# A change to a kernel

A Trainium2 kernel in raw Bass. Each change is traced through the code before it is run; then its result is given, and at the end why.

## The inputs

From the reference program:

~~~python
kernel_name = 'mk_seq_postln_d1_jaxref_r4_e7b352'
~~~

The reference program's inputs, by name, type and shape:

~~~text
L0_attn_x: float32 [1, 4096, 256]
L0_attn_time_decay: float32 [256]
L0_attn_time_first: float32 [256]
L0_attn_time_mix_k: float32 [1, 1, 256]
L0_attn_time_mix_v: float32 [1, 1, 256]
L0_attn_time_mix_r: float32 [1, 1, 256]
L0_attn_Wk: float32 [256, 256]
L0_attn_Wv: float32 [256, 256]
L0_attn_Wr: float32 [256, 256]
L0_attn_Wo: float32 [256, 256]
L0_ffn_w_gate: int32 [768, 256]
L0_ffn_w_up: int32 [768, 256]
L0_ffn_w_down: int32 [256, 768]
~~~

## The kernel

This version passes the check below. Parts that the changes do not touch are left out, as marked.

~~~python
import concourse.bass as bass
from concourse import mybir
from contextlib import ExitStack
def rwkv_swiglu_kernel(nc: bass.Bass, xT: bass.AP, x: bass.AP, params: bass.AP, wk: bass.AP, wv: bass.AP,
                       wr: bass.AP, wo: bass.AP, wg: bass.AP, wu: bass.AP, wd: bass.AP, out: bass.AP):
    f32 = mybir.dt.float32
    f32r = mybir.dt.float32r
    i32 = mybir.dt.int32
    ALU = mybir.AluOpType
    ACT = mybir.ActivationFunctionType
    P = 128
    T, C = x.shape
    H = wd.shape[0]
    N = 512
    NC = T // N + 1
    CH = C // P
    NT = N // P
    NM = H // P
    NP = NM - 2
    NH = 3
    SCALE = 1.0 / 127.0
    EPS = 1e-5
    EXACT = 4096.0
    START = -1e38
    DECAY, FIRST, MIX = 0, 1, 2
    K, V, R = range(3)
    IN_NEW, IN_OLD, OUT = range(3)
    NW = 3
    CAP = 30.0
    xT_v = xT.rearrange("(h p) t -> p h t", p=P)
    x_v = x.rearrange("(n p) c -> p n c", p=P)
    out_v = out.rearrange("(n p) c -> p n c", p=P)
    ctx = ExitStack()
    with ctx:
        def sb(name, shape, dt=f32):
            return ctx.enter_context(nc.sbuf_tensor(name, shape, dt))
        def ps(name, shape):
            return ctx.enter_context(nc.psum_tensor(name, shape, f32))
        def sem(name):
            return ctx.enter_context(nc.semaphore(name))
        xt = sb("xt", [P, CH, N + 1])
        xt0 = sb("xt0", [P, CH, N // 2 + 1])
        xrow = sb("xrow", [P, NT, C])
# ... lines 44 to 46 left out
        eps = sb("eps", [P, 1])
# ... lines 48 to 50 left out
        woT = sb("woT", [P, CH, C])
# ... lines 52 to 56 left out
        wd_r = sb("wd_r", [P, NM, C], f32r)
        wg_f = wg_i[:, :, :].bitcast(f32)
        wu_f = wu_i[:, :, :].bitcast(f32)
        wd_f = wd_i[:, :, :].bitcast(f32)
# ... lines 61 to 66 left out
        ident = sb("ident", [P, P])
# ... lines 68 to 77 left out
        rwkv = sb("rwkv", [P, CH, N])
        res1 = sb("res1", [P, NT, C])
        stats1 = sb("stats1", [P, NT, 6])
        mv1 = sb("mv1", [P, NT, 2])
        lnv1 = sb("lnv1", [P, NT])
        rstd1 = sb("rstd1", [P, NT])
        shift1 = sb("shift1", [P, NT])
        x1 = sb("x1", [P, NT, C])
        x1_last = xt0[:, :, 0:C]
        res2_last = mix[:, 1, K, :, 0:C]
        y_last = mix[:, 1, V, :, 0:C]
        x1hi = sb("x1hi", [P, CH, N], f32r)
        x1lo = sb("x1lo", [P, CH, N], f32r)
        act = sb("act", [P, 2, N])
        hid = sb("hid", [P, NH, N])
        dx0 = act[:, 0, :].rearrange("p (h n) -> p h n", h=CH)
        mix0 = hid[:, :, :].rearrange("p i (h n) -> p i h n", h=CH)
        hhi = sb("hhi", [P, NM, N], f32r)
        hlo = sb("hlo", [P, NM, N], f32r)
        res2 = sb("res2", [P, NT, C])
        stats2 = sb("stats2", [P, NT, 6])
        mv2 = sb("mv2", [P, NT, 2])
        lnv2 = sb("lnv2", [P, NT])
        rstd2 = sb("rstd2", [P, NT])
        shift2 = sb("shift2", [P, NT])
        y = sb("y", [P, NT, C])
        bank_a = ps("bank_a", [P, 2, N])
        bank_b = ps("bank_b", [P, 2, N])
        bank_c = ps("bank_c", [P, 2, N])
        bank_d = ps("bank_d", [P, 2, N])
        attn = bank_b[:, :, :].rearrange("p b (n c) -> p (b n) c", c=C)
        ffn = bank_a[:, :, :].rearrange("p b (n c) -> p (b n) c", c=C)
        par_in = sem("par_in")
        wk_in = sem("wk_in")
        wv_in = sem("wv_in")
        wr_in = sem("wr_in")
        wo_in = sem("wo_in")
        wg_in = sem("wg_in")
# ... lines 116 to 119 left out
        xrow_in = sem("xrow_in")
        stored = sem("stored")
# ... lines 122 to 166 left out
        attn_ready = sem("attn_ready")
        res1_ready = sem("res1_ready")
        stats1_ready = sem("stats1_ready")
        mv1_ready = sem("mv1_ready")
        lnv1_ready = sem("lnv1_ready")
        rstd1_ready = sem("rstd1_ready")
        shift1_ready = sem("shift1_ready")
        x1_ready = sem("x1_ready")
        x1T_ready = sem("x1T_ready")
# ... lines 176 to 180 left out
        hid_ready = sem("hid_ready")
        hhi_ready = sem("hhi_ready")
        hlo_ready = sem("hlo_ready")
        hlo_last_ready = sem("hlo_last_ready")
        ffn_ready = sem("ffn_ready")
        res2_ready = sem("res2_ready")
        stats2_ready = sem("stats2_ready")
        mv2_ready = sem("mv2_ready")
        lnv2_ready = sem("lnv2_ready")
        rstd2_ready = sem("rstd2_ready")
        shift2_ready = sem("shift2_ready")
        y_ready = sem("y_ready")
        y_last_ready = sem("y_last_ready")
        block = ctx.enter_context(nc.Block())
        def first(c):
            return isinstance(c, int) and c == 0
        def last(c):
            return isinstance(c, int) and c == NC - 1
        def steps(c):
            return N // 2 if isinstance(c, int) and c in (0, NC - 1) else N
        def start(c):
            return 0 if first(c) else c * N - N // 2
        def x1_of(c):
            return x1_last if last(c) else x1
        def gate_bank(c):
            return bank_c if last(c) else bank_a
        def up_bank(c):
            return bank_d if last(c) else bank_b
        def halved(c):
            return N // steps(c)
        def place(c, i):
            return (1, 0, 2)[i] if isinstance(c, int) and c == 2 else i
        @block.sync
        def _(sp):
            def rows(c):
                return bass.ds(0 if first(c) else c * NT - NT // 2, steps(c) // P)
            def load_xt(c):
                if isinstance(c, int) and c == 2:
                    sp.wait_ge(last_steps_done, 1)
                elif not (isinstance(c, int) and c == 1):
                    sp.wait_ge(mixed, (c - 2) * (3 * CH))
                sp.dma_start(xt[:, :, 0:steps(c) + 1],
                             xT_v[:, :, bass.ds(start(c), steps(c) + 1)]).then_inc(xt_in, 16)
            def load_xrow(c):
                if not first(c):
                    sp.wait_ge(res1_ready, c * 2)
                sp.dma_start(xrow[:, 0:steps(c) // P, :],
                             x_v[:, rows(c), :]).then_inc(xrow_in, 16)
            def store(c):
                sp.wait_ge(y_ready, c * NT + NT)
                sp.dma_start(out_v[:, rows(c), :], y[:, 0:steps(c) // P, :]).then_inc(stored, 16)
            def store_half(c, b):
                sp.wait_ge(y_ready, c * NT + 2 * b + 2)
                sp.dma_start(out_v[:, bass.ds(c * NT - NT // 2 + 2 * b, 2), :],
                             y[:, 2 * b:2 * b + 2, :]).then_inc(stored, 16)
            def store_last():
                c = NC - 1
                sp.wait_ge(y_last_ready, steps(c) // P)
                sp.dma_start(out_v[:, rows(c), :], y_last[:, :, :]).then_inc(stored, 16)
            sp.dma_start(xt0[:, :, :], xT_v[:, :, 0:steps(0) + 1]).then_inc(xt0_in, 16)
            sp.dma_start(wkT[:, :, :], wk.rearrange("(h p) d -> p h d", p=P)).then_inc(wk_in, 16)
            load_xt(1)
            sp.dma_start(wg_i[:, :, :], wg.rearrange("(h p) n -> p h n", p=P)).then_inc(wg_in, 16)
            sp.dma_start(wu_i[:, :, :], wu.rearrange("(h p) n -> p h n", p=P)).then_inc(wu_in, 16)
            sp.dma_start(wd_i[:, :, :], wd.rearrange("(m p) c -> p m c", p=P)).then_inc(wd_in, 16)
            sp.dma_start(woT[:, :, :], wo.rearrange("(h p) d -> p h d", p=P)).then_inc(wo_in, 16)
            load_xrow(0)
            load_xt(2)
            load_xrow(1)
            load_xt(3)
            load_xrow(2)
            load_xt(4)
            def store_and_loads(j):
                store(j - 2)
                load_xrow(j + 1)
                load_xt(j + 3)
            store_and_loads(2)
            with sp.Fori(3, NC - 4) as j:
                store_and_loads(j)
            store_and_loads(NC - 4)
            store(NC - 5)
            load_xrow(NC - 2)
            store(NC - 4)
            load_xrow(NC - 1)
            store(NC - 3)
            store_half(NC - 2, 0)
            store_half(NC - 2, 1)
            store_last()
            sp.wait_ge(stored, 16 * (NC + 1))
        @block.gpsimd
        def _(pool):
            def diff(c, h):
                if h == 0:
                    pool.wait_ge(xt_in, c * 16)
                n = steps(c)
                nc.gpsimd.tensor_tensor(dx[:, h, 0:n], xt[:, h, 1:n + 1], xt[:, h, 0:n],
                                        ALU.subtract).then_inc(dx_ready, 1)
            def mixing(c, s, i, h):
                pool.wait_ge(dx_scaled, (c - 1) * (3 * CH) + (place(c, i) * CH + h + 1))
                n = steps(c)
                nc.gpsimd.tensor_tensor(mix[:, s, i, h, 0:n], mix[:, s, i, h, 0:n], xt[:, h, 0:n],
                                        ALU.add).then_inc(mixed, 1)
            def den_sum(c, h):
                pool.wait_ge(bb_ready, c * CH + (h + 1))
                pool.wait_ge(wts_ready, c * (NW * CH) + (NW * h + NW))
                pool.wait_ge(rwkv_ready, c)
                n = steps(c)
                nc.gpsimd.tensor_tensor(den[:, h, 0:n], wts[:, OUT, h, 0:n], state[:, 1, h, 0:n],
                                        ALU.add).then_inc(den_ready, 1)
            def out_arg(c, h):
                pool.wait_ge(gap_ready, c * CH + (h + 1))
                n = steps(c)
                nc.gpsimd.tensor_scalar(wts[:, OUT, h, 0:n], gap[:, h, 0:n], par[:, FIRST, h:h + 1], CAP, ALU.add,
                                        ALU.min).then_inc(out_arg_ready, 1)
            def carry_max(c):
                pool.wait_ge(gap_ready, (c - 1) * CH + CH)
                n = steps(c - 1)
                nc.gpsimd.tensor_copy(pmax[:, :, 0:1], pmax[:, :, n:n + 1]).then_inc(pmax_carried, 1)
            def carry_state(c):
                pool.wait_ge(num_ready_dve, c)
                n = steps(c - 1)
                nc.gpsimd.tensor_copy(state[:, :, :, 0:1], state[:, :, :, n:n + 1]).then_inc(state_carried, 1)
            def low_part(c, m):
                pool.wait_ge(hhi_ready, c * NM + (m + 1))
                if not first(c):
                    pool.wait_ge(ffn_ready, c * 2)
                n = steps(c)
                nc.gpsimd.tensor_tensor(hlo[:, m, 0:n], hid[:, m % NH, 0:n], hhi[:, m, 0:n].bitcast(f32),
                                        ALU.subtract).then_inc(hlo_ready, 1)
            def mix_chunk(c, s, which=range(3)):
                for i in which:
                    for h in range(CH):
                        mixing(c, s, i, h)
            def diffs(c):
                for h in range(CH):
                    diff(c, h)
# ... lines 317 to 381 left out
        def _(sc):
            def weight(c, i, h):
                if i == OUT:
                    sc.wait_ge(out_arg_ready, c * CH + (h + 1))
                else:
                    sc.wait_ge(args_ready, c * (2 * CH) + (h * 2 + i + 1))
                n = steps(c)
                nc.scalar.activation(wts[:, i, h, 0:n], wts[:, i, h, 0:n], ACT.Exp,
                                     scale=-1.0 if i == IN_OLD else 1.0).then_inc(wts_ready, 1)
            def scale_dx(c, s, i, h):
                sc.wait_ge(dx_ready, (c - 1) * CH + (h + 1))
                if not (isinstance(c, int) and c < 3):
                    sc.wait_ge([k_ready, v_ready, r_ready][i], (c - 1) * CH)
                n = steps(c)
                nc.scalar.activation(mix[:, s, i, h, 0:n], dx[:, h, 0:n], ACT.Copy,
                                     scale=par[:, MIX + i, h:h + 1]).then_inc(dx_scaled, 1)
            def scale_chunk(c, s, which=range(3)):
                for i in which:
                    for h in range(CH):
                        scale_dx(c, s, i, h)
            def norm1(c):
                if last(c):
                    return
                sc.wait_ge(shift1_ready, c + 1)
                sc.wait_ge(x1T_ready, c * CH)
                sc.wait_ge(res2_ready, c * 2)
                for q in range(steps(c) // P):
                    nc.scalar.activation(x1_of(c)[:, q, :], res1[:, q, :], ACT.Identity, bias=shift1[:, q:q + 1],
                                         scale=rstd1[:, q:q + 1]).then_inc(x1_ready, halved(c))
            def norm2(c, rows):
                if 0 in rows:
                    sc.wait_ge(shift2_ready, c + 1)
                    if not first(c):
                        sc.wait_ge(stored, c * 16)
                for q in rows:
                    nc.scalar.activation(y[:, q, :], res2[:, q, :], ACT.Identity, bias=shift2[:, q:q + 1],
                                         scale=rstd2[:, q:q + 1]).then_inc(y_ready, halved(c))
            def log_den(c):
                sc.wait_ge(den_ready, c * CH + CH)
                n = steps(c)
                nc.scalar.activation(den[:, :, 0:n], den[:, :, 0:n], ACT.Ln, scale=2.0).then_inc(ln_ready, 1)
            def reciprocal(c):
                sc.wait_ge(ln_ready, c + 1)
                n = steps(c)
                nc.scalar.activation(den[:, :, 0:n], den[:, :, 0:n], ACT.Exp, scale=-1.0).then_inc(rec_ready, 1)
            def receptance(c):
                sc.wait_ge(r_ready, c * CH + CH)
                if not first(c):
                    sc.wait_ge(gated, c)
                n = steps(c)
                nc.scalar.activation(recv[:, :, 0:n], bank_c[:, :, 0:n], ACT.Tanh, scale=0.5).then_inc(recv_ready, 1)
            def rstd(c, mv, lnv, rs, mv_ready, lnv_ready, rstd_ready):
                sc.wait_ge(mv_ready, c * NT + NT)
                nt = steps(c) // P
                nc.scalar.activation(lnv[:, 0:nt], mv[:, 0:nt, 1], ACT.Ln, bias=eps[:, 0:1]).then_inc(lnv_ready, 1)
                sc.wait_ge(lnv_ready, c + 1)
                nc.scalar.activation(rs[:, 0:nt], lnv[:, 0:nt], ACT.Exp, scale=-0.5).then_inc(rstd_ready, 1)
            def x1_high(c, h):
                sc.wait_ge(x1T_ready, c * CH + (h + 1))
                if not first(c):
                    sc.wait_ge(up_ready, c * NM)
                n = steps(c)
                nc.scalar.activation(x1hi[:, h, 0:n], bank_b[:, h, 0:n], ACT.Copy).then_inc(x1hi_ready, 1)
            def silu(c, m):
                sc.wait_ge(gate_ready, c * NM + (m + 1))
                if not (first(c) and m < 2):
                    sc.wait_ge(hid_ready, c * NM + (m - 1))
                n = steps(c)
                nc.scalar.activation(act[:, m % 2, 0:n], gate_bank(c)[:, m % 2, 0:n], ACT.Silu,
                                     scale=SCALE).then_inc(act_ready, 1)
            def hid_high(c, m):
                sc.wait_ge(hid_ready, c * NM + (m + 1))
                if not first(c):
                    sc.wait_ge(ffn_ready, c * 2)
                n = steps(c)
                nc.scalar.activation(hhi[:, m, 0:n], hid[:, m % NH, 0:n], ACT.Copy).then_inc(hhi_ready, 1)
            def round_(j, s, ahead, nxt):
                sc.preload_act_table_set("silu_and_others")
# ... lines 460 to 476 left out
                reciprocal(j)
                if last(j):
                    hid_high(j - 1, NM - 2)
                    hid_high(j - 1, NM - 1)
                if isinstance(j, int) and j == 1:
                    scale_chunk(2, 0, [K, R])
                if isinstance(j, int) and j == 1:
                    scale_chunk(3, s, [K])
                elif ahead:
                    scale_chunk(j + 2, s)
                first_norm(j, nxt)
            def first_norm(j, nxt):
                rstd(j, mv1, lnv1, rstd1, mv1_ready, lnv1_ready, rstd1_ready)
                norm1(j)
                if not first(j) and not last(j):
                    rstd(j - 1, mv2, lnv2, rstd2, mv2_ready, lnv2_ready, rstd2_ready)
                if nxt:
                    weights(j + 1, 0, range(2))
                x1_high(j, 0)
                x1_high(j, 1)
                if isinstance(j, int) and j == 1:
                    scale_chunk(3, 1, [V, R])
                if nxt:
                    weights(j + 1, 0, [OUT])
                    weights(j + 1, 1)
            def range_check(n, i):
                w_int, w_in, half = ((wg_i, wg_in, 1), (wu_i, wu_in, 1), (wd_i, wd_in, NM // 2))[n]
                sc.wait_ge(w_in, 16)
                if n + i > 0:
                    sc.wait_ge(squares_ready, 2 * n + i)
                w_half = w_int[:, i * half:(i + 1) * half, :].rearrange("p a b -> p (a b)")
                nc.scalar.activation(y[:, :, :].rearrange("p a b -> p (a b)")[:, 0:H], w_half, ACT.Square,
                                     scale=1.0 / EXACT,
                                     accum_out=squares[:, 2 * n + i:2 * n + i + 1]).then_inc(squares_ready, 1)
            def weights(c, h, which=range(NW)):
                for i in which:
                    weight(c, i, h)
# ... lines 514 to 517 left out
            sc.wait_ge(par_in, 16)
            nc.scalar.activation(decay[:, :], par[:, DECAY, :], ACT.Exp).then_inc(decay_exp, 1)
            for h in range(CH):
                sc.wait_ge(dx0_ready, h + 1)
                nc.scalar.activation(mix0[:, R, h, :], dx0[:, h, :], ACT.Copy,
                                     scale=par[:, MIX + R, h:h + 1]).then_inc(r0_scaled, 1)
            weights(0, 0)
            weights(0, 1, range(2))
# ... lines 526 to 543 left out
                round_(j, 1, True, True)
                round_(j + 1, 0, True, True)
            round_(NC - 2, 1, False, True)
            round_(NC - 1, 0, False, False)
            sc.preload_act_table_set("silu_and_others")
            for m in range(NM):
                silu(NC - 1, m)
                if m > 0:
                    hid_high(NC - 1, m - 1)
            hid_high(NC - 1, NM - 1)
            sc.preload_act_table_set("natural_log_exp_and_others")
            rstd(NC - 2, mv2, lnv2, rstd2, mv2_ready, lnv2_ready, rstd2_ready)
            norm2(NC - 2, range(NT))
            rstd(NC - 1, mv2, lnv2, rstd2, mv2_ready, lnv2_ready, rstd2_ready)
        @block.vector
        def _(dve):
            def running_max(c, h):
                dve.wait_ge(k_ready, c * CH + (h + 1))
                if not first(c):
                    dve.wait_ge(pmax_carried, c)
                n = steps(c)
                nc.vector.tensor_tensor_scan(pmax[:, h, 1:n + 1], neg_decay[:, h:h + 1].broadcast_to([P, n]),
                                             bank_a[:, h, 0:n], pmax[:, h, 0:1], ALU.add,
                                             ALU.max).then_inc(pmax_ready, 1)
            def gaps(c, h):
                dve.wait_ge(pmax_ready, c * CH + (h + 1))
                n = steps(c)
                nc.vector.tensor_tensor(gap[:, h, 0:n], bank_a[:, h, 0:n], pmax[:, h, 0:n],
                                        ALU.subtract).then_inc(gap_ready, 1)
            def exp_args(c, h):
                dve.wait_ge(gap_ready, c * CH + (h + 1))
                n = steps(c)
                for i in (IN_NEW, IN_OLD):
                    nc.vector.tensor_scalar(wts[:, i, h, 0:n], gap[:, h, 0:n], decay[:, h:h + 1], 0.0, ALU.add,
                                            ALU.max if i == IN_OLD else ALU.min).then_inc(args_ready, 1)
            def weights_there(c, h):
                dve.wait_ge(wts_ready, c * (NW * CH) + (NW * h + 2))
            def scan_bb(c, h):
                weights_there(c, h)
                if not first(c):
                    dve.wait_ge(state_carried, c)
                n = steps(c)
                nc.vector.tensor_tensor_scan(state[:, 1, h, 1:n + 1], wts[:, IN_OLD, h, 0:n], wts[:, IN_NEW, h, 0:n],
                                             state[:, 1, h, 0:1], ALU.mult, ALU.add).then_inc(bb_ready, 1)
            def new_kv(c, h):
                dve.wait_ge(v_ready, c * CH + (h + 1))
                n = steps(c)
                nc.vector.tensor_tensor(kv[:, h, 0:n], wts[:, IN_NEW, h, 0:n], bank_d[:, h, 0:n],
                                        ALU.mult).then_inc(kv_ready, 1)
            def scan_aa(c, h):
                dve.wait_ge(kv_ready, c * CH + (h + 1))
                n = steps(c)
                nc.vector.tensor_tensor_scan(state[:, 0, h, 1:n + 1], wts[:, IN_OLD, h, 0:n], kv[:, h, 0:n],
                                             state[:, 0, h, 0:1], ALU.mult, ALU.add).then_inc(aa_ready, 1)
            def den_sum(c):
                dve.wait_ge(bb_ready, c * CH + CH)
                dve.wait_ge(wts_ready, c * (NW * CH) + NW * CH)
                if not first(c):
                    dve.wait_ge(rwkv_ready, c)
                n = steps(c)
                nc.vector.tensor_tensor(den[:, :, 0:n], wts[:, OUT, :, 0:n], state[:, 1, :, 0:n],
                                        ALU.add).then_inc(den_ready, CH)
            def num_new(c):
                dve.wait_ge(aa_ready, c * CH + CH)
                dve.wait_ge(wts_ready, c * (NW * CH) + NW * CH)
                n = steps(c)
                nc.vector.tensor_tensor(kv[:, :, 0:n], wts[:, OUT, :, 0:n], bank_d[:, :, 0:n],
                                        ALU.mult).then_inc(num_parts, 1)
            def numerator(c):
                dve.wait_ge(num_parts, c + 1)
                dve.wait_ge(aa_ready, c * CH + CH)
                n = steps(c)
                nc.vector.tensor_tensor(num[:, :, 0:n], kv[:, :, 0:n], state[:, 0, :, 0:n],
                                        ALU.add).then_inc(num_ready_dve, 1)
            def gate_num(c):
                dve.wait_ge(num_ready_dve, c + 1)
                dve.wait_ge(recv_ready, c + 1)
                n = steps(c)
                nc.vector.scalar_tensor_tensor(out=num[:, :, 0:n], in0=recv[:, :, 0:n], scalar=1.0, in1=num[:, :, 0:n],
                                               op0=ALU.add, op1=ALU.mult).then_inc(gated, 1)
            def divide(c):
                dve.wait_ge(gated, c + 1)
                dve.wait_ge(rec_ready, c + 1)
                if not first(c):
                    dve.wait_ge(attn_ready, c * 2)
                n = steps(c)
                nc.vector.tensor_tensor(rwkv[:, :, 0:n], num[:, :, 0:n], den[:, :, 0:n],
                                        ALU.mult).then_inc(rwkv_ready, 1)
            def row_stats(c, res, stats, res_ready, stats_ready, tiles=None):
                for q in tiles or range(steps(c) // P):
                    if q % 2 == 0:
                        dve.wait_ge(res_ready, c * 2 + halved(c) * (q // 2 + 1))
                    nc.vector.bn_stats(stats[:, q, :], res[:, q, :]).then_inc(stats_ready, halved(c))
            def mean_var(c, stats, mv, mv_ready):
                for q in range(steps(c) // P):
                    nc.vector.bn_aggr(mv[:, q, :], stats[:, q, :]).then_inc(mv_ready, halved(c))
            def residual1_stats(c):
                dve.wait_ge(xrow_in, c * 16 + 16)
                if not first(c):
                    dve.wait_ge(x1_ready, c * NT)
                for b in range(2 // halved(c)):
                    dve.wait_ge(attn_ready, c * 2 + halved(c) * (b + 1))
                    nc.vector.tensor_tensor(res1[:, 2 * b:2 * b + 2, :], attn[:, 2 * b:2 * b + 2, :],
                                            xrow[:, 2 * b:2 * b + 2, :], ALU.add).then_inc(res1_ready, halved(c))
                    row_stats(c, res1, stats1, res1_ready, stats1_ready, (2 * b, 2 * b + 1))
            def norm_rows(c, out, res, mv, rs, rstd_ready, ready, count):
                dve.wait_ge(rstd_ready, c + 1)
                for q in range(steps(c) // P):
                    nc.vector.tensor_scalar(out[:, q, :], res[:, q, :], mv[:, q, 0:1], rs[:, q:q + 1],
                                            ALU.subtract, ALU.mult).then_inc(ready, count)
            def shift_rows1(c):
                dve.wait_ge(rstd1_ready, c + 1)
                nt = steps(c) // P
                nc.vector.scalar_tensor_tensor(out=shift1[:, 0:nt], in0=mv1[:, 0:nt, 0], scalar=-1.0, in1=rstd1[:, 0:nt],
                                               op0=ALU.mult, op1=ALU.mult).then_inc(shift1_ready, 1)
            def x1_low(c, h):
                dve.wait_ge(x1hi_ready, c * CH + (h + 1))
                if not first(c):
                    dve.wait_ge(up_ready, c * NM)
                n = steps(c)
                nc.vector.tensor_tensor(x1lo[:, h, 0:n], bank_b[:, h, 0:n], x1hi[:, h, 0:n].bitcast(f32),
                                        ALU.subtract).then_inc(x1lo_ready, 1)
            def product(c, m):
                dve.wait_ge(act_ready, c * NM + (m + 1))
                dve.wait_ge(up_ready, c * NM + (m + 1))
                if m >= NH:
                    dve.wait_ge(hlo_ready, c * NP + (m - NH + 1))
                elif m < NH - (NM - NP) and not first(c):
                    dve.wait_ge(hlo_ready, (c - 1) * NP + (m + NM - NH + 1))
                n = steps(c)
                nc.vector.tensor_tensor(hid[:, m % NH, 0:n], up_bank(c)[:, m % 2, 0:n], act[:, m % 2, 0:n],
                                        ALU.mult).then_inc(hid_ready, 1)
            def low_part(c, m):
                dve.wait_ge(hhi_ready, c * NM + (m + 1))
                if not first(c):
                    dve.wait_ge(ffn_ready, c * 2)
                n = steps(c)
                nc.vector.tensor_tensor(hlo[:, m, 0:n], hid[:, m % NH, 0:n], hhi[:, m, 0:n].bitcast(f32),
                                        ALU.subtract).then_inc(hlo_last_ready, 1)
            def residual2(c, banks=range(2)):
                if not first(c) and not last(c):
                    dve.wait_ge(y_ready, c * NT)
                for b in banks:
                    dve.wait_ge(ffn_ready, c * 2 + halved(c) * (b + 1))
                    nc.vector.scalar_tensor_tensor(out=(res2_last if last(c) else res2)[:, 2 * b:2 * b + 2, :], in0=ffn[:, 2 * b:2 * b + 2, :],
                                                   scalar=SCALE * SCALE, in1=x1_of(c)[:, 2 * b:2 * b + 2, :],
                                                   op0=ALU.mult, op1=ALU.add).then_inc(res2_ready, halved(c))
            def shift_rows2(c):
                dve.wait_ge(rstd2_ready, c + 1)
                nt = steps(c) // P
                nc.vector.scalar_tensor_tensor(out=shift2[:, 0:nt], in0=mv2[:, 0:nt, 0], scalar=-1.0, in1=rstd2[:, 0:nt],
                                               op0=ALU.mult, op1=ALU.mult).then_inc(shift2_ready, 1)
            def round_(j, ffn, nxt):
                def hidden(m):
                    if ffn:
                        product(j - 1, m)
# ... lines 700 to 717 left out
                    divide(j)
                    low_part(j - 1, NM - 2)
                    low_part(j - 1, NM - 1)
                else:
                    hidden(5)
                    gate_num(j)
                    if ffn:
                        low_part(j - 1, NM - 2)
                    if ffn:
                        low_part(j - 1, NM - 1)
                    divide(j)
                if last(j):
                    norm_stats1(j)
                    norm_rows(j, x1_last, res1, mv1, rstd1, rstd1_ready, x1_ready, halved(j))
                    residual2(j - 1, [0])
                    x1_low(j, 0)
                    x1_low(j, 1)
                    residual2(j - 1, [1])
                    return
                if first(j):
                    running_max(1, 0)
                    running_max(1, 1)
                    norm_stats1(0)
                    gaps(1, 0)
                    shift_rows1(0)
                    gaps(1, 1)
# ... lines 744 to 752 left out
                row_stats(j - 1, res2, stats2, res2_ready, stats2_ready)
                dve.wait_ge(stats2_ready, (j - 1) * NT + NT)
                residual1_stats(j)
                dve.wait_ge(stats1_ready, j * NT + NT)
                mean_var(j, stats1, mv1, mv1_ready)
                mean_var(j - 1, stats2, mv2, mv2_ready)
# ... lines 759 to 768 left out
            def range_flag():
                dve.wait_ge(squares_ready, 6)
                nc.vector.tensor_reduce(squares_max[:, :], squares[:, :], mybir.AxisListType.X,
                                        ALU.max).then_inc(squares_max_ready, 1)
                dve.wait_ge(squares_max_ready, 1)
                nc.vector.tensor_scalar(out_of_range[:, :], squares_max[:, :], 1.0, None,
                                        ALU.is_gt).then_inc(out_of_range_ready, 1)
            def wide_flag():
                dve.wait_ge(out_of_range_total, 1)
                nc.vector.tensor_scalar(wide[:, :], bank_a[0:1, 0, 0:1], 1.0, None, ALU.min).then_inc(wide_ready, 1)
            def begin_recurrence(c):
                scan_bb(c, 0)
                new_kv(c, 0)
            def norm_stats1(c):
                residual1_stats(c)
                dve.wait_ge(stats1_ready, c * NT + NT)
                mean_var(c, stats1, mv1, mv1_ready)
# ... lines 786 to 790 left out
            def mix0_step(i, h):
                dve.wait_ge(dx0_ready, h + 1)
                nc.vector.scalar_tensor_tensor(out=mix0[:, i, h, :], in0=dx0[:, h, :],
                                               scalar=par[:, MIX + i, h:h + 1], in1=xt0[:, h, 0:steps(0)],
                                               op0=ALU.mult, op1=ALU.add).then_inc(kv0_mixed, 1)
            dve.wait_ge(xt0_in, 16)
            for h in range(CH):
                nc.vector.tensor_tensor(dx0[:, h, :], xt0[:, h, 1:steps(0) + 1], xt0[:, h, 0:steps(0)],
                                        ALU.subtract).then_inc(dx0_ready, 1)
                if h == 0:
                    dve.wait_ge(par_in, 16)
# ... lines 802 to 804 left out
            dve.wait_ge(decay_exp, 1)
            nc.vector.tensor_scalar(neg_decay[:, :], decay[:, :], -1.0, None, ALU.mult).then_inc(decay_ready, 1)
            dve.wait_ge(consts_ready, 1)
            dve.wait_ge(decay_ready, 1)
# ... lines 809 to 815 left out
            for j in range(3, NC - 2):
                round_(j, True, True)
            round_(NC - 2, True, True)
            round_(NC - 1, True, False)
            for m in range(NM):
                product(NC - 1, m)
                if m in (1, 2, 3, 4):
                    row_stats(NC - 2, res2, stats2, res2_ready, stats2_ready, [m - 1])
            dve.wait_ge(stats2_ready, (NC - 1) * NT)
            mean_var(NC - 2, stats2, mv2, mv2_ready)
            low_part(NC - 1, NM - 2)
            low_part(NC - 1, NM - 1)
            shift_rows2(NC - 2)
            residual2(NC - 1, [0])
            row_stats(NC - 1, res2_last, stats2, res2_ready, stats2_ready)
            dve.wait_ge(stats2_ready, NC * NT)
            mean_var(NC - 1, stats2, mv2, mv2_ready)
            norm_rows(NC - 1, y_last, res2_last, mv2, rstd2, rstd2_ready, y_last_ready, 1)
        @block.tensor
        def _(pe):
            def keep_warm(bank, times):
                for _ in range(times):
                    nc.tensor.matmul(bank[:, 0, 0:C], zeros[:, 0:P], zeros[:, :], start=True, stop=True)
            def project(c, s, i, halves=range(CH)):
                w, bank, ready = ((wkT, bank_a, k_ready), (wvT, bank_d, v_ready), (wrT, bank_c, r_ready))[i]
                if first(c):
                    mixed0 = r0_mixed if i == R else kv0_mixed
                    before = 0 if i == R else i * CH
                    pe.wait_ge(mixed0, before + 1)
                else:
                    pe.wait_ge(mixed, (c - 2) * (3 * CH) + (place(c, i) + 1) * CH)
                n = steps(c)
                mixed_x = mix0 if first(c) else mix[:, s]
                if not first(c):
                    if i == K:
                        pe.wait_ge(gap_ready, c * CH)
                        if not (isinstance(c, int) and c < 2):
                            pe.wait_ge(res2_ready, (c - 1) * 2)
                    elif i == V:
                        pe.wait_ge(num_parts, c)
                for d in halves:
                    if i == R and not first(c):
                        pe.wait_ge(recv_ready, c)
                    for h in range(CH):
                        if first(c) and d == 0 and h > 0:
                            pe.wait_ge(mixed0, before + h + 1)
                        mm = nc.tensor.matmul(bank[:, d, 0:n], w[:, h, d * P:(d + 1) * P], mixed_x[:, i, h, 0:n],
                                              start=(h == 0), stop=(h == CH - 1))
                    mm.then_inc(ready, 1)
            def project_last_step(i, halves=range(CH)):
                w, bank = ((wkT, bank_a), (wvT, bank_d), (wrT, bank_c))[i]
# ... lines 867 to 877 left out
                if i == V and halves[-1] == CH - 1:
                    mm.then_inc(last_steps_done, 1)
            def project_change(i):
                w, bank, ready = ((wkT, bank_a, k_ready), (wvT, bank_d, v_ready), (wrT, bank_c, r_ready))[i]
                for d in range(CH):
                    for h in range(CH):
                        pe.wait_ge(dx_scaled, i * CH + h + 1)
                        mm = nc.tensor.matmul(bank[:, d, :], w[:, h, d * P:(d + 1) * P], mix[:, 1, i, h, :],
                                              start=False, stop=(h == CH - 1))
                    mm.then_inc(ready, 1)
            def attention_out(c):
                pe.wait_ge(rwkv_ready, c + 1)
                if not first(c):
                    pe.wait_ge(hid_ready, c * NM)
                for q in range(steps(c) // P):
                    for h in range(CH):
                        mm = nc.tensor.matmul(attn[:, q, :], rwkv[:, h, q * P:(q + 1) * P], woT[:, h, :],
                                              start=(h == 0), stop=(h == CH - 1))
                    if q % 2 == 1:
                        mm.then_inc(attn_ready, halved(c))
            def transpose_x1(c):
                pe.wait_ge(x1_ready, c * NT + NT)
                for h in range(CH):
                    for q in range(steps(c) // P):
                        mm = nc.tensor.transpose(bank_b[:, h, q * P:(q + 1) * P], x1_of(c)[:, q, h * P:(h + 1) * P],
                                                 ident[:, :])
                    mm.then_inc(x1T_ready, 1)
            def gate_up(c, tiles, full):
                if 0 in tiles:
                    if first(c):
                        pe.wait_ge(gap_ready, 2 * CH)
                    elif not last(c):
                        pe.wait_ge(gap_ready, c * CH + 2 * CH)
                for m in tiles:
                    for w, bank, ready in ((wg_f if full else wg_r, gate_bank(c), gate_ready),
                                           (wu_f if full else wu_r, up_bank(c), up_ready)):
                        if not (first(c) and m < 2):
                            pe.wait_ge(act_ready if ready is gate_ready else hid_ready, c * NM + (m - 1))
                        for part, part_ready in ((x1hi, x1hi_ready), (x1lo, x1lo_ready)):
                            for h in range(CH):
# ... lines 918 to 922 left out
                                mm = nc.tensor.matmul(bank[:, m % 2, 0:steps(c)], w[:, h, m * P:(m + 1) * P], xp,
                                                      start=(h == 0 and part is x1hi),
                                                      stop=(h == CH - 1 and part is x1lo))
                        mm.then_inc(ready, 1)
            def down(c, tiles, full):
                w = wd_f if full else wd_r
                if 0 in tiles:
                    if last(c):
                        pe.wait_ge(res2_ready, c * 2)
                    else:
                        pe.wait_ge(act_ready, c * NM + NM)
                for m in tiles:
                    pe.wait_ge(hhi_ready, c * NM + (m + 1))
                    if m < NP:
                        pe.wait_ge(hlo_ready, c * NP + (m + 1))
                    else:
                        pe.wait_ge(hlo_last_ready, c * (NM - NP) + (m - NP + 1))
                    for q in range(steps(c) // P):
                        for part in (hhi, hlo):
                            hp = part[:, m, q * P:(q + 1) * P]
                            mm = nc.tensor.matmul(ffn[:, q, :], hp.bitcast(f32) if full else hp, w[:, m, :],
                                                  start=(m == 0 and q % 2 == 0 and part is hhi),
                                                  stop=(m == NM - 1 and part is hlo), skip_group_check=True)
                        if m == NM - 1 and q % 2 == 1:
                            mm.then_inc(ffn_ready, halved(c))
            def ffn_products(j, full):
                if full:
                    pe.wait_ge(ffn_w_f32_ready, 3)
                gate_up(j - 1, range(2), full)
                gate_up(j - 1, range(2, NM), full)
                if last(j):
                    down(j - 1, range(NM // 2), full)
                    attention_out(j)
                    down(j - 1, range(NM // 2, NM), full)
                elif isinstance(j, int) and j == 1:
                    down(0, range(3), full)
                    project(2, 0, V)
                    down(0, range(3, NM), full)
                else:
                    down(j - 1, range(NM), full)
            def round_(j, s, ffn, nxt, full=False):
                if ffn:
                    ffn_products(j, full)
                if first(j):
                    project_last_step(K)
                    project_change(K)
                    project_last_step(R)
# ... lines 970 to 976 left out
                if nxt and not first(j):
                    project(j + 1, s, K)
                    if not (isinstance(j, int) and j == 1):
                        project(j + 1, s, V)
                if last(j + 1):
                    project(j + 1, s, R)
                if isinstance(j, int) and j == 1:
                    project(j + 1, s, R, [0])
                if first(j):
                    pe.wait_ge(ident_ready, 1)
                if last(j):
                    pe.wait_ge(recv_ready, NC)
                    keep_warm(bank_c, 2)
                transpose_x1(j)
                if first(j):
                    project_change(R)
                    pe.wait_ge(gap_ready, 2 * CH)
                    pe.wait_ge(out_of_range_ready, 1)
                    nc.tensor.matmul(bank_a[0:1, 0, 0:1], ones[:, :], out_of_range[:, :],
                                     start=True, stop=True).then_inc(out_of_range_total, 1)
                    pe.wait_ge(wide_ready, 1)
                if nxt and not first(j) and not last(j + 1):
                    project(j + 1, s, R, [1] if isinstance(j, int) and j == 1 else range(CH))
            pe.wait_ge(zeros_ready, 1)
            keep_warm(bank_c, 4)
# ... lines 1002 to 1011 left out
            pe.wait_ge(wd_ready, 1)
            def rounds(full):
                round_(1, 0, True, True, full)
                round_(2, 1, True, True, full)
                with pe.Fori(3, NC - 2, 2) as j:
                    round_(j, 0, True, True, full)
                    round_(j + 1, 1, True, True, full)
                round_(NC - 2, 0, True, True, full)
                round_(NC - 1, 1, True, False, full)
                ffn_products(NC, full)
# ... lines 1022 to 1025 left out
def kernel(**inputs):
# ... lines 1027 to 1044 left out
    args = [nc.dram_tensor(k, v.shape, mybir.dt.from_np(v.dtype), kind="ExternalInput").ap()
            for k, v in arrays.items()]
    out = nc.dram_tensor("out", x.shape, mybir.dt.float32, kind="ExternalOutput").ap()
# ... lines 1048 to 1051 left out
~~~

## The check

Each version is built for the chip and then run in the instruction-level simulator with its race detector on. The run must end, and the outputs must be finite and agree with the reference within bounds. A version can fail by a data race, a semaphore race, a deadlock, NaN or inf, wrong values, a read of memory that it has not written, or a refusal by the build. The simulator fills memory that was never written with NaN and refuses most reads of bytes that still belong to an earlier tile. The race detector takes semaphore waits and drains, with what follows from them, as order. Queue order serves between TensorE's matmuls and transposes, except in the row-tile case below; on another engine it does not order a compute instruction's write after an earlier compute instruction's read, whatever the distance. It also counts as data races, when nothing orders them, two engines on one PSUM bank and 32-partition quadrant, reads included; two matmuls from different row tiles of one tiling mode into one bank and quadrant; and two Pool instructions in which different Q7 cores both read or both write the same 16 partitions, the cores being counted from each operand's start partition. A wait on an engine's compute instruction covers its earlier compute instructions. Most reads of SBUF or PSUM bytes last written under another tensor's name are refused, padding included.

## Change 1, to the kernel above

~~~diff
--- before.py
+++ after.py
@@ -100,6 +100,9 @@
         lnv2 = sb("lnv2", [P, NT])
         rstd2 = sb("rstd2", [P, NT])
         shift2 = sb("shift2", [P, NT])
+        mv2_last = sb("mv2_last", [P, 2, 2])
+        lnv2_last = sb("lnv2_last", [P, 2])
+        rstd2_last = sb("rstd2_last", [P, 2])
         y = sb("y", [P, NT, C])
         bank_a = ps("bank_a", [P, 2, N])
         bank_b = ps("bank_b", [P, 2, N])
@@ -190,6 +193,7 @@
         rstd2_ready = sem("rstd2_ready")
         shift2_ready = sem("shift2_ready")
         y_ready = sem("y_ready")
+        y_upper_ready = sem("y_upper_ready")
         y_last_ready = sem("y_last_ready")
         block = ctx.enter_context(nc.Block())
         def first(c):
@@ -229,14 +233,14 @@
             def store(c):
                 sp.wait_ge(y_ready, c * NT + NT)
                 sp.dma_start(out_v[:, rows(c), :], y[:, 0:steps(c) // P, :]).then_inc(stored, 16)
-            def store_half(c, b):
-                sp.wait_ge(y_ready, c * NT + 2 * b + 2)
-                sp.dma_start(out_v[:, bass.ds(c * NT - NT // 2 + 2 * b, 2), :],
-                             y[:, 2 * b:2 * b + 2, :]).then_inc(stored, 16)
-            def store_last():
+            def store_upper():
+                c = NC - 2
+                sp.wait_ge(y_upper_ready, 2)
+                sp.dma_start(out_v[:, bass.ds(c * NT - NT // 2 + 2, 2), :], y[:, 2:4, :]).then_inc(stored, 16)
+            def store_last(q):
                 c = NC - 1
-                sp.wait_ge(y_last_ready, steps(c) // P)
-                sp.dma_start(out_v[:, rows(c), :], y_last[:, :, :]).then_inc(stored, 16)
+                sp.wait_ge(y_last_ready, q + 1)
+                sp.dma_start(out_v[:, bass.ds(c * NT - NT // 2 + q, 1), :], y_last[:, q:q + 1, :]).then_inc(stored, 16)
             sp.dma_start(xt0[:, :, :], xT_v[:, :, 0:steps(0) + 1]).then_inc(xt0_in, 16)
             sp.dma_start(wkT[:, :, :], wk.rearrange("(h p) d -> p h d", p=P)).then_inc(wk_in, 16)
             load_xt(1)
@@ -263,10 +267,10 @@
             store(NC - 4)
             load_xrow(NC - 1)
             store(NC - 3)
-            store_half(NC - 2, 0)
-            store_half(NC - 2, 1)
-            store_last()
-            sp.wait_ge(stored, 16 * (NC + 1))
+            store_last(0)
+            store_last(1)
+            store_upper()
+            sp.wait_ge(stored, 16 * (NC + 2))
         @block.gpsimd
         def _(pool):
             def diff(c, h):
@@ -436,6 +440,12 @@
                 nc.scalar.activation(lnv[:, 0:nt], mv[:, 0:nt, 1], ACT.Ln, bias=eps[:, 0:1]).then_inc(lnv_ready, 1)
                 sc.wait_ge(lnv_ready, c + 1)
                 nc.scalar.activation(rs[:, 0:nt], lnv[:, 0:nt], ACT.Exp, scale=-0.5).then_inc(rstd_ready, 1)
+            def rstd_row(c, q, mv, lnv, rs, mv_ready, lnv_ready, rstd_ready):
+                sc.wait_ge(mv_ready, c * NT + 2 * (q + 1))
+                nc.scalar.activation(lnv[:, q:q + 1], mv[:, q:q + 1, 1], ACT.Ln,
+                                     bias=eps[:, 0:1]).then_inc(lnv_ready, 1)
+                sc.wait_ge(lnv_ready, c + q + 1)
+                nc.scalar.activation(rs[:, q:q + 1], lnv[:, q:q + 1], ACT.Exp, scale=-0.5).then_inc(rstd_ready, 1)
             def x1_high(c, h):
                 sc.wait_ge(x1T_ready, c * CH + (h + 1))
                 if not first(c):
@@ -486,7 +496,11 @@
                     scale_chunk(j + 2, s)
                 first_norm(j, nxt)
             def first_norm(j, nxt):
-                rstd(j, mv1, lnv1, rstd1, mv1_ready, lnv1_ready, rstd1_ready)
+                if last(j):
+                    for q in range(steps(j) // P):
+                        rstd_row(j, q, mv1, lnv1, rstd1, mv1_ready, lnv1_ready, rstd1_ready)
+                else:
+                    rstd(j, mv1, lnv1, rstd1, mv1_ready, lnv1_ready, rstd1_ready)
                 norm1(j)
                 if not first(j) and not last(j):
                     rstd(j - 1, mv2, lnv2, rstd2, mv2_ready, lnv2_ready, rstd2_ready)
@@ -553,8 +567,12 @@
             hid_high(NC - 1, NM - 1)
             sc.preload_act_table_set("natural_log_exp_and_others")
             rstd(NC - 2, mv2, lnv2, rstd2, mv2_ready, lnv2_ready, rstd2_ready)
-            norm2(NC - 2, range(NT))
-            rstd(NC - 1, mv2, lnv2, rstd2, mv2_ready, lnv2_ready, rstd2_ready)
+            rstd_row(NC - 1, 0, mv2_last, lnv2_last, rstd2_last, mv2_ready, lnv2_ready, rstd2_ready)
+            norm2(NC - 2, [0])
+            rstd_row(NC - 1, 1, mv2_last, lnv2_last, rstd2_last, mv2_ready, lnv2_ready, rstd2_ready)
+            norm2(NC - 2, [1])
+            sc.wait_ge(y_ready, (NC - 2) * NT + 2)
+            nc.scalar.dma_start(out_v[:, bass.ds((NC - 2) * NT - NT // 2, 2), :], y[:, 0:2, :]).then_inc(stored, 16)
         @block.vector
         def _(dve):
             def running_max(c, h):
@@ -646,6 +664,26 @@
                     nc.vector.tensor_tensor(res1[:, 2 * b:2 * b + 2, :], attn[:, 2 * b:2 * b + 2, :],
                                             xrow[:, 2 * b:2 * b + 2, :], ALU.add).then_inc(res1_ready, halved(c))
                     row_stats(c, res1, stats1, res1_ready, stats1_ready, (2 * b, 2 * b + 1))
+            def residual1_row(c, q):
+                dve.wait_ge(attn_ready, c * 2 + q + 1)
+                nc.vector.tensor_tensor(res1[:, q, :], attn[:, 2 * q, :], xrow[:, q, :], ALU.add).then_inc(res1_ready, 1)
+            def residual2_row(c, q):
+                dve.wait_ge(ffn_ready, c * 2 + q + 1)
+                nc.vector.scalar_tensor_tensor(out=res2_last[:, q, :], in0=ffn[:, 2 * q, :], scalar=SCALE * SCALE,
+                                               in1=x1_last[:, q, :], op0=ALU.mult, op1=ALU.add).then_inc(res2_ready, 1)
+            def stats_row(c, q, res, stats, mv, res_ready, stats_ready, mv_ready):
+                dve.wait_ge(res_ready, c * 2 + q + 1)
+                nc.vector.bn_stats(stats[:, q, :], res[:, q, :]).then_inc(stats_ready, 2)
+                dve.wait_ge(stats_ready, c * NT + 2 * (q + 1))
+                nc.vector.bn_aggr(mv[:, q, :], stats[:, q, :]).then_inc(mv_ready, 2)
+            def norm_row(c, q, out, res, mv, rs, rstd_ready, ready, count):
+                dve.wait_ge(rstd_ready, c + q + 1)
+                nc.vector.tensor_scalar(out[:, q, :], res[:, q, :], mv[:, q, 0:1], rs[:, q:q + 1],
+                                        ALU.subtract, ALU.mult).then_inc(ready, count)
+            def norm2_upper(q):
+                dve.wait_ge(stored, (NC - 2) * 16)
+                nc.vector.tensor_scalar(y[:, q, :], res2[:, q, :], mv2[:, q, 0:1], rstd2[:, q:q + 1],
+                                        ALU.subtract, ALU.mult).then_inc(y_upper_ready, 1)
             def norm_rows(c, out, res, mv, rs, rstd_ready, ready, count):
                 dve.wait_ge(rstd_ready, c + 1)
                 for q in range(steps(c) // P):
@@ -727,8 +765,13 @@
                         low_part(j - 1, NM - 1)
                     divide(j)
                 if last(j):
-                    norm_stats1(j)
-                    norm_rows(j, x1_last, res1, mv1, rstd1, rstd1_ready, x1_ready, halved(j))
+                    dve.wait_ge(xrow_in, j * 16 + 16)
+                    dve.wait_ge(x1_ready, j * NT)
+                    for q in range(steps(j) // P):
+                        residual1_row(j, q)
+                        stats_row(j, q, res1, stats1, mv1, res1_ready, stats1_ready, mv1_ready)
+                    for q in range(steps(j) // P):
+                        norm_row(j, q, x1_last, res1, mv1, rstd1, rstd1_ready, x1_ready, 2)
                     residual2(j - 1, [0])
                     x1_low(j, 0)
                     x1_low(j, 1)
@@ -825,12 +868,15 @@
             mean_var(NC - 2, stats2, mv2, mv2_ready)
             low_part(NC - 1, NM - 2)
             low_part(NC - 1, NM - 1)
+            residual2_row(NC - 1, 0)
+            stats_row(NC - 1, 0, res2_last, stats2, mv2_last, res2_ready, stats2_ready, mv2_ready)
             shift_rows2(NC - 2)
-            residual2(NC - 1, [0])
-            row_stats(NC - 1, res2_last, stats2, res2_ready, stats2_ready)
-            dve.wait_ge(stats2_ready, NC * NT)
-            mean_var(NC - 1, stats2, mv2, mv2_ready)
-            norm_rows(NC - 1, y_last, res2_last, mv2, rstd2, rstd2_ready, y_last_ready, 1)
+            residual2_row(NC - 1, 1)
+            stats_row(NC - 1, 1, res2_last, stats2, mv2_last, res2_ready, stats2_ready, mv2_ready)
+            norm_row(NC - 1, 0, y_last, res2_last, mv2_last, rstd2_last, rstd2_ready, y_last_ready, 1)
+            norm2_upper(2)
+            norm_row(NC - 1, 1, y_last, res2_last, mv2_last, rstd2_last, rstd2_ready, y_last_ready, 1)
+            norm2_upper(3)
         @block.tensor
         def _(pe):
             def keep_warm(bank, times):
@@ -891,10 +937,21 @@
                     pe.wait_ge(hid_ready, c * NM)
                 for q in range(steps(c) // P):
                     for h in range(CH):
-                        mm = nc.tensor.matmul(attn[:, q, :], rwkv[:, h, q * P:(q + 1) * P], woT[:, h, :],
+                        mm = nc.tensor.matmul(attn[:, 2 * q if last(c) else q, :], rwkv[:, h, q * P:(q + 1) * P], woT[:, h, :],
                                               start=(h == 0), stop=(h == CH - 1))
-                    if q % 2 == 1:
+                    if last(c):
+                        mm.then_inc(attn_ready, 1)
+                    elif q % 2 == 1:
                         mm.then_inc(attn_ready, halved(c))
+            def transpose_x1_last():
+                c = NC - 1
+                for q in range(steps(c) // P):
+                    pe.wait_ge(x1_ready, c * NT + 2 * (q + 1))
+                    for h in range(CH):
+                        mm = nc.tensor.transpose(bank_b[:, h, q * P:(q + 1) * P], x1_last[:, q, h * P:(h + 1) * P],
+                                                 ident[:, :])
+                        if q == 1:
+                            mm.then_inc(x1T_ready, 1)
             def transpose_x1(c):
                 pe.wait_ge(x1_ready, c * NT + NT)
                 for h in range(CH):
@@ -945,6 +1002,24 @@
                                                   stop=(m == NM - 1 and part is hlo), skip_group_check=True)
                         if m == NM - 1 and q % 2 == 1:
                             mm.then_inc(ffn_ready, halved(c))
+            def down_last(full):
+                c = NC - 1
+                w = wd_f if full else wd_r
+                pe.wait_ge(res2_ready, c * 2)
+                for q, tiles in ((0, range(5)), (1, range(3)), (0, range(5, NM)), (1, range(3, NM))):
+                    for m in tiles:
+                        pe.wait_ge(hhi_ready, c * NM + (m + 1))
+                        if m < NP:
+                            pe.wait_ge(hlo_ready, c * NP + (m + 1))
+                        else:
+                            pe.wait_ge(hlo_last_ready, c * (NM - NP) + (m - NP + 1))
+                        for part in (hhi, hlo):
+                            hp = part[:, m, q * P:(q + 1) * P]
+                            mm = nc.tensor.matmul(ffn[:, 2 * q, :], hp.bitcast(f32) if full else hp, w[:, m, :],
+                                                  start=(m == 0 and part is hhi),
+                                                  stop=(m == NM - 1 and part is hlo), skip_group_check=True)
+                    if m == NM - 1:
+                        mm.then_inc(ffn_ready, 1)
             def ffn_products(j, full):
                 if full:
                     pe.wait_ge(ffn_w_f32_ready, 3)
@@ -954,6 +1029,8 @@
                     down(j - 1, range(NM // 2), full)
                     attention_out(j)
                     down(j - 1, range(NM // 2, NM), full)
+                elif isinstance(j, int) and j == NC:
+                    down_last(full)
                 elif isinstance(j, int) and j == 1:
                     down(0, range(3), full)
                     project(2, 0, V)
@@ -986,7 +1063,8 @@
                     pe.wait_ge(ident_ready, 1)
                 if last(j):
                     pe.wait_ge(recv_ready, NC)
-                    keep_warm(bank_c, 2)
+                    transpose_x1_last()
+                    return
                 transpose_x1(j)
                 if first(j):
                     project_change(R)
~~~

### Trace

1. The hunks, in order.
- New SBUF `mv2_last` [P,2,2], `lnv2_last`, `rstd2_last` [P,2]; new semaphore `y_upper_ready`.
- SP: `store_half` removed; `store_upper` (y[:,2:4]) and per-row `store_last(q)` added; final wait `16 * (NC + 2)`.
- ScalarE: `rstd_row` per row, used in `first_norm` for the last chunk; the tail interleaves `rstd_row`, `norm2(NC-2,[0])`, `[1]`, then a ScalarE DMA of y[:,0:2].
- DVE: per-row `residual1_row`, `residual2_row`, `stats_row`, `norm_row`, `norm2_upper`; the last round and the tail use them.
- PE: `attention_out` writes `attn[:, 2q]` for the last chunk; `transpose_x1_last`; `down_last` writes `ffn[:, 2q]`; `keep_warm(bank_c, 2)` removed, early `return`.

2. Constants. N=512, NT=4. `bank_a` is [P,2,N] indexed by h, so CH=2, C=256. `attn` and `ffn` rows 0,1 sit in bank 0 and rows 2,3 in bank 1. For the last chunk L=NC-1, steps=256, two rows, halved=2. So `attn[:, 2q]` and `ffn[:, 2q]` put q=0 in bank 0, q=1 in bank 1.

3. `stored` count. `store(0)`..`store(NC-3)` are NC-2 stores (j-2 runs 0..NC-6, then NC-5, NC-4, NC-3). Old: +2 halves +1 = NC+1, matching the old constant. New: +2 `store_last`, +1 `store_upper`, +1 ScalarE DMA = NC+2. It matches. Rows: chunk NC-2 starts at 4(NC-2)-2; the ScalarE DMA covers 2 rows, `store_upper` the next 2, `store_last` 4L-2+q. Every output row is written once.

4. Can `wait_ge(stored, (NC-2)*16)` be met by other increments? It is used in `norm2(NC-2,[0])` and `norm2_upper`, and means store(NC-3) landed. The Trainium skill, DMA: Bandwidth & Descriptors, warns that DMAs in flight on one semaphore can fill each other's count. In the old code every later store waited on `y_ready`, which came after that wait. Now `store_last(0)` waits only on `y_last_ready >= 1`, from `norm_row(L,0,...)`, which waits `rstd2_ready >= L+1`, from `rstd_row(L,0)`. On ScalarE that comes before `norm2(NC-2,[0])`, and on DVE `norm_row(L,0)` comes before `norm2_upper(2)`. So `store_last(0)` is not behind either `stored` wait.

5. Is store(NC-3) complete before `store_last(0)` issues by another path? SP issues store(NC-3), then `store_last(0)` with only the `y_last_ready` wait. A wait for `stored >= (NC-2)*16` appears only in `norm2(NC-2)`, `norm2_upper` and the final wait. The previous `norm2(NC-3)` waits `(NC-3)*16`, which covers store(NC-4) only. Before both DMAs the count is 16(NC-3). With both in flight, the value 16(NC-2) can be reached by `store_last(0)`'s increments, or a mix, while store(NC-3) still reads `y`. The issue of `store_last(0)` is ordered with neither ScalarE's wait nor DVE's wait in `norm2_upper(2)`. The same page states completion is not FIFO per issuing engine. A wait that different increments can meet: this is a semaphore race, and behind it a write of `y` rows against the store's read.

6. Last round, attention. PE: `attention_out(L)` waits `rwkv_ready >= L+1` and `hid_ready >= L*NM` (bank_b free of `up` products). It increments `attn_ready` to 2L+1, then 2L+2. DVE `residual1_row(L,0)` waits 2L+1 and reads bank 0 while PE writes bank 1: separate banks. Both rows use `start=(h == 0)` in their own bank. `xrow_in` and `x1_ready >= L*NT` waits are kept, so `res1` and `xrow` stay guarded.

7. `stats_row` counts. `res1_ready` 2L+q+1; `stats1_ready` and `mv1_ready` step by 2 from 4L to 4L+2, 4L+4, the values waited. `rstd_row`: `lnv1_ready` starts at L, waits L+q+1; `rstd1_ready` reaches L+1, L+2 as `norm_row` waits. No later user of those counts is printed.

8. `transpose_x1_last` against DVE reads of `attn`. For q=0 it writes `bank_b[:, h, 0:128]` for h=0 and h=1, both banks, after `x1_ready >= 4L+2`. That increment comes from `norm_row(L,0)`, issued on DVE after both `residual1_row` calls; a wait on an engine's compute instruction covers its earlier compute instructions, so the read of bank 1 is done. `x1T_ready` gets 2L+1 at (q=1,h=0), 2L+2 at (q=1,h=1). `x1_high(L,0)` reads bank 0 while PE writes bank 1. No overlap. The `recv_ready` wait stays; nothing went with `keep_warm`.

9. `down_last`. `res2_ready >= 2L` covers `residual2(L-1,[1])`, the last reads of `ffn` in bank_a; gate and up for L use bank_c, bank_d. q=0 runs m 0..4 then 5..NM-1, q=1 runs 0..2 then 3..NM-1. Each has one `start` at m=0 in its own bank; the Trainium skill, PSUM — Partial Sum Buffer, says `first_mm` clears only that bank. `ffn_ready` rises to 2L+1 after the third group and 2L+2 after the fourth; the first two end at m=4, m=2, not NM-1 for NM above 5. `residual2_row(L,0)` reads bank 0 while PE finishes bank 1.

10. Tail stats. `stats_row(L,0)` writes `stats2[:,0]`, which `mean_var(NC-2)` read on DVE. It first waits `res2_ready >= 2L+1`, from a later DVE instruction, which covers those reads. `mv2_ready` is 4L after `mean_var(NC-2)`, then 4L+2, 4L+4. `rstd2_ready`: L after `rstd(NC-2)`, then L+1, L+2. `mv2_last`, `lnv2_last`, `rstd2_last` are each written before being read, behind those waits.

11. Deadlock? ScalarE `norm2(NC-2,[0])` needs `shift2_ready >= L`, from `shift_rows2(NC-2)`, which needs `rstd2_ready >= L`, given earlier. DVE `norm_row(L,1)` needs `rstd_row(L,1)`, which follows `norm2[0]` and needs `stats_row(L,1)`, issued earlier on DVE. `stored` reaches 16(NC-2) from store(NC-3) independently. The ScalarE DMA waits `y_ready >= 4(NC-2)+2`, reached by its two own rows. No cycle forms.

12. `norm2_upper(q)` reads `res2` rows 2,3, `mv2`, `rstd2` behind earlier DVE waits on `rstd2_ready`; its two scalars are fp32. Writes to y[:,2:4] are disjoint from ScalarE's y[:,0:2]; their only guard against store(NC-3) is the ambiguous wait of step 5. Parts of `round_` and `gate_up` are left out and are not guessed at.

13. Weighing. Counts, banks and new buffers close. The one open fault is step 5: `store_last(0)` now increments `stored` without being ordered after the waits at `(NC-2)*16`, so those waits can be met by a different DMA's increments. The data race on `y` follows from that and ranks second. The forecast is a semaphore race on `stored`.

Verdict before the run: it fails with a semaphore race (chance of passing: 22 in 100).

### Result

The version failed with a semaphore race.

~~~text
SemaphoreRace: SP (I-140) increments semaphore 111:stored from 112 to 128 and is not ordered after Activation (I-1314)'s wait for it >= 112, which can be met by SP (I-138) (incremented it to 112) and also by this update: on hardware the wait may pass after either.
~~~

## Trying a fix

Step 5 found this: `SP (I-140)` is `store_last(0)`, `SP (I-138)` is `store(NC-3)`, and 112 is `(NC - 2) * 16` with NC = 9, waited for in `norm2(NC-2, [0])`. SP must wait for that count before `store_last(0)`; this also covers `norm2_upper`.

~~~diff
--- before.py
+++ after.py
@@ -268,4 +268,5 @@
             load_xrow(NC - 1)
             store(NC - 3)
+            sp.wait_ge(stored, 16 * (NC - 2))
             store_last(0)
             store_last(1)
~~~

Every increment past 112 now follows the increments that the waits at 112 counted: the SP stores through the new wait, the ScalarE DMA through its own. The total stays `16 * (NC + 2)`. `store(NC-3)` needs only `y_ready` from `norm2(NC-3)`, so the new wait closes no cycle. The remaining risk is a second fault, which the first one hid, in the per-row tail or on lines left out; the counts recounted there close. Chance of passing: 86 in 100.

The patched version passed the check.

The pass confirms that an SP wait at `16 * (NC - 2)` removes the fault; the patched version was not run on a chip. It cures it, giving up the overlap of `store_last(0)` with `store(NC-3)`. "SP must wait" is too strong: a separate semaphore for the tail stores is another repair. "needs only `y_ready`" overlooks SP order: `load_xrow(NC - 1)` waits on `res1_ready` first.

## Why change 1 failed

An increment that a wait did not count is safe when ordered after that wait, or after the increments it counted; the race detector's message applies this. Before the change, `store_half(NC - 2, 0)` waited on `y_ready`, which `norm2` raised after its `stored` wait. On a chip, ScalarE could overwrite `y` while `store(NC - 3)` still reads it, so the harm is real, though timing-dependent (not run).

The trace in hindsight. Steps 4 and 5 decided it. Two side remarks are wrong. Step 4 says every later store in the old code waited on `y_ready`, but `store_last` waited on `y_last_ready`; it came after the `stored` wait through SP's program order behind `store_half`, and through `rstd(NC - 1, ...)`, which ScalarE issued after `norm2(NC - 2, range(NT))`. Step 5 lists the final wait among those at `(NC-2)*16`, but in the failing version it is `16 * (NC + 2)`. The message does not name the DVE wait in `norm2_upper(2)`; in the patched version the SP wait orders the increments of the SP tail stores after those that this wait counts, and ScalarE's own wait does so for its DMA, which closes the follow-on race on `y` too. Step 2 inferred CH=2 from bank shapes, not from a printed input shape.

To carry over. When stores are reordered or added on a shared DMA semaphore, list every wait on an intermediate count and check that each new increment is ordered after that wait or after the increments it counts; otherwise add such a wait before the new DMA, or give the new DMAs their own semaphore.
